# Pool-engine ordering in the banded-attention loop, and per-slot semaphores for the double-buffered linear-attention phase

A Trainium2 kernel in raw Bass, reviewed for correctness before it was run.

## The reference

~~~python
import numpy as np
import jax
import jax.numpy as jnp
def _softmax(x, axis=-1):
    return jax.nn.softmax(x, axis=axis)
def _gelu(x):
    return jax.nn.gelu(x, approximate=True)
def _silu(x):
    return jax.nn.silu(x)
def _sigmoid(x):
    return jax.nn.sigmoid(x)
def _layernorm(x, axis=-1, eps=1e-05):
    m = jnp.mean(x, axis=axis, keepdims=True)
    v = jnp.var(x, axis=axis, keepdims=True)
    return (x - m) / jnp.sqrt(v + eps)
def _scatter_add(tgt, idx, src, axis=0):
    return tgt.at[idx].add(src)
def _segment_sum(src, seg, n):
    return jax.ops.segment_sum(src, seg, n)
kernel_name = 'mk_hybrid_d1_jaxref_r8_e373a1'
def setup_inputs(seed: int=0):
    np.random.seed(seed)
    _w = jnp.asarray
    def _L0_attn_a_setup():
        import jax, jax.numpy as jnp
        import numpy as np
        B, T, E = (4, 128, 128)
        H, D = (16, 64)
        HID = H * D
        WINDOW = 32
        INF = 10000.0
        def _sin_cos_neg(seq_len, d):
            pos = jnp.arange(-seq_len + 1, seq_len, dtype=jnp.float32)
            freqs = jnp.arange(0, d, 2, dtype=jnp.float32)
            inv = 1.0 / 10000.0 ** (freqs / d)
            pe = pos[:, None] * inv[None, :]
            return jnp.concatenate([jnp.sin(pe), jnp.cos(pe)], axis=-1)
        key = jax.random.key(seed)
        ks = jax.random.split(key, 8)
        return {'x': jax.random.normal(ks[0], (B, T, E), jnp.float32), 'W_q': jax.random.normal(ks[1], (E, HID), jnp.float32) / np.sqrt(E), 'W_k': jax.random.normal(ks[2], (E, HID), jnp.float32) / np.sqrt(E), 'W_v': jax.random.normal(ks[3], (E, HID), jnp.float32) / np.sqrt(E), 'content_bias': 0.02 * jax.random.normal(ks[4], (H, D), jnp.float32), 'relative_bias': 0.02 * jax.random.normal(ks[5], (H, D), jnp.float32), 'W_rel': jax.random.normal(ks[6], (D, D), jnp.float32) / np.sqrt(D), 'b_rel': jnp.zeros((D,), jnp.float32), 'W_o': jax.random.normal(ks[7], (HID, E), jnp.float32) / np.sqrt(HID), 'b_o': jnp.zeros((E,), jnp.float32)}
    _L0_attn_a_in = _L0_attn_a_setup()
    def _L0_attn_b_setup():
        import jax, jax.numpy as jnp
        import numpy as np
        def apply_rope(x):
            b, h, n, d = x.shape
            half = d // 2
            freqs = jnp.arange(0, half, dtype=x.dtype) / half
            theta = 1.0 / 1250 ** freqs
            positions = jnp.arange(n, dtype=x.dtype)
            angles = positions[:, None] * theta[None, :]
            cos = jnp.cos(angles)[None, None, :, :]
            sin = jnp.sin(angles)[None, None, :, :]
            x1 = x[..., ::2]
            x2 = x[..., 1::2]
            r1 = x1 * cos - x2 * sin
            r2 = x1 * sin + x2 * cos
            return jnp.stack([r1, r2], axis=-1).reshape(b, h, n, d)
        key = jax.random.key(seed)
        ks = jax.random.split(key, 4)
        B, N, D = (2, 256, 128)
        x = jax.random.normal(ks[0], (B, N, D), dtype=jnp.float32)
        w_qkv = jax.random.normal(ks[1], (D, 3 * D), dtype=jnp.float32) * (1.0 / np.sqrt(D))
        b_qkv = jnp.zeros((3 * D,), dtype=jnp.float32)
        w_out = jax.random.normal(ks[2], (D, D), dtype=jnp.float32) * (1.0 / np.sqrt(D))
        b_out = jnp.zeros((D,), dtype=jnp.float32)
        return {'x': x, 'w_qkv': w_qkv, 'b_qkv': b_qkv, 'w_out': w_out, 'b_out': b_out}
    _L0_attn_b_in = _L0_attn_b_setup()
    def _L0_ffn_setup():
        import jax, jax.numpy as jnp
        import numpy as np
        DIM = 128
        def _reference_tuple_inner(x, W_r, W_k, W_v, mu_r, mu_k):
            B, T, C = x.shape
            x_prev = jnp.concatenate([jnp.zeros((B, 1, C), x.dtype), x[:, :-1, :]], axis=1)
            xr = mu_r * x + (1.0 - mu_r) * x_prev
            xk = mu_k * x + (1.0 - mu_k) * x_prev
            r = jax.nn.sigmoid(jnp.einsum('btc,dc->btd', xr, W_r))
            k = jnp.einsum('btc,dc->btd', xk, W_k)
            k_act = jnp.square(jax.nn.relu(k))
            out = r * jnp.einsum('btc,dc->btd', k_act, W_v)
            new_state = x[:, -1, :]
            return (out, new_state)
        key = jax.random.key(seed)
        ks = jax.random.split(key, 6)
        B, T, C = (8, 256, DIM)
        x = jax.random.normal(ks[0], (B, T, C), dtype=jnp.float32)
        s = 1.0 / np.sqrt(C)
        W_r = jax.random.uniform(ks[1], (C, C), jnp.float32, -s, s)
        W_k = jax.random.uniform(ks[2], (C, C), jnp.float32, -s, s)
        W_v = jax.random.uniform(ks[3], (C, C), jnp.float32, -s, s)
        mu_r = jax.random.uniform(ks[4], (C,), jnp.float32)
        mu_k = jax.random.uniform(ks[5], (C,), jnp.float32)
        return {'x': x, 'W_r': W_r, 'W_k': W_k, 'W_v': W_v, 'mu_r': mu_r, 'mu_k': mu_k}
    _L0_ffn_in = _L0_ffn_setup()
    _d = {'L0_attn_a_x': _L0_attn_a_in['x'], 'L0_attn_a_W_q': _L0_attn_a_in['W_q'], 'L0_attn_a_W_k': _L0_attn_a_in['W_k'], 'L0_attn_a_W_v': _L0_attn_a_in['W_v'], 'L0_attn_a_content_bias': _L0_attn_a_in['content_bias'], 'L0_attn_a_relative_bias': _L0_attn_a_in['relative_bias'], 'L0_attn_a_W_rel': _L0_attn_a_in['W_rel'], 'L0_attn_a_b_rel': _L0_attn_a_in['b_rel'], 'L0_attn_a_W_o': _L0_attn_a_in['W_o'], 'L0_attn_a_b_o': _L0_attn_a_in['b_o'], 'L0_attn_b_w_qkv': _L0_attn_b_in['w_qkv'], 'L0_attn_b_b_qkv': _L0_attn_b_in['b_qkv'], 'L0_attn_b_w_out': _L0_attn_b_in['w_out'], 'L0_attn_b_b_out': _L0_attn_b_in['b_out'], 'L0_ffn_W_r': _L0_ffn_in['W_r'], 'L0_ffn_W_k': _L0_ffn_in['W_k'], 'L0_ffn_W_v': _L0_ffn_in['W_v'], 'L0_ffn_mu_r': _L0_ffn_in['mu_r'], 'L0_ffn_mu_k': _L0_ffn_in['mu_k']}
    _x0 = _d['L0_attn_a_x']
    _d['L0_attn_a_x'] = jax.random.normal(jax.random.fold_in(jax.random.key(seed), 1), (2, 1024, 128), dtype=_x0.dtype)
    del _x0
    return _d
def reference(L0_attn_a_x, L0_attn_a_W_q, L0_attn_a_W_k, L0_attn_a_W_v, L0_attn_a_content_bias, L0_attn_a_relative_bias, L0_attn_a_W_rel, L0_attn_a_b_rel, L0_attn_a_W_o, L0_attn_a_b_o, L0_attn_b_w_qkv, L0_attn_b_b_qkv, L0_attn_b_w_out, L0_attn_b_b_out, L0_ffn_W_r, L0_ffn_W_k, L0_ffn_W_v, L0_ffn_mu_r, L0_ffn_mu_k):
    def _L0_attn_a_ref(x, W_q, W_k, W_v, content_bias, relative_bias, W_rel, b_rel, W_o, b_o):
        import jax, jax.numpy as jnp
        import numpy as np
        B, T, E = (4, 128, 128)
        H, D = (16, 64)
        HID = H * D
        WINDOW = 32
        INF = 10000.0
        def _sin_cos_neg(seq_len, d):
            pos = jnp.arange(-seq_len + 1, seq_len, dtype=jnp.float32)
            freqs = jnp.arange(0, d, 2, dtype=jnp.float32)
            inv = 1.0 / 10000.0 ** (freqs / d)
            pe = pos[:, None] * inv[None, :]
            return jnp.concatenate([jnp.sin(pe), jnp.cos(pe)], axis=-1)
        b, t, e = x.shape
        q = (x @ W_q).reshape(b, t, H, D)
        k = (x @ W_k).reshape(b, t, H, D)
        v = (x @ W_v).reshape(b, t, H, D)
        content_logits = jnp.einsum('bthd,bThd->bhtT', q + content_bias, k)
        enc = _sin_cos_neg(t, D)
        i = jnp.arange(t)
        idx = i[None, :] - i[:, None] + t - 1
        rel_keys = enc[idx] @ W_rel + b_rel
        relative_logits = jnp.einsum('bthd,Ttd->bhtT', q + relative_bias, rel_keys)
        attn = (content_logits + relative_logits) * (1.0 / jnp.sqrt(jnp.float32(HID)))
        band = (jnp.abs(i[:, None] - i[None, :]) <= WINDOW // 2).astype(attn.dtype)
        attn = attn + -INF * (1.0 - band)
        p = jax.nn.softmax(attn, axis=-1)
        out = jnp.einsum('bhtT,bThd->bthd', p, v).reshape(b, t, HID)
        return out @ W_o + b_o
    def _L0_attn_b_ref(x, w_qkv, b_qkv, w_out, b_out):
        import jax, jax.numpy as jnp
        import numpy as np
        def apply_rope(x):
            b, h, n, d = x.shape
            half = d // 2
            freqs = jnp.arange(0, half, dtype=x.dtype) / half
            theta = 1.0 / 1250 ** freqs
            positions = jnp.arange(n, dtype=x.dtype)
            angles = positions[:, None] * theta[None, :]
            cos = jnp.cos(angles)[None, None, :, :]
            sin = jnp.sin(angles)[None, None, :, :]
            x1 = x[..., ::2]
            x2 = x[..., 1::2]
            r1 = x1 * cos - x2 * sin
            r2 = x1 * sin + x2 * cos
            return jnp.stack([r1, r2], axis=-1).reshape(b, h, n, d)
        B, N, D = x.shape
        H = 16
        hd = D // H
        qkv = x @ w_qkv + b_qkv
        q, k, v = jnp.split(qkv, 3, axis=-1)
        to_heads = lambda t: t.reshape(B, N, H, hd).transpose(0, 2, 1, 3)
        q, k, v = (to_heads(q), to_heads(k), to_heads(v))
        q = jax.nn.elu(q) + 1
        k = jax.nn.elu(k) + 1
        rot_q = apply_rope(q)
        rot_k = apply_rope(k)
        attn_num = jnp.einsum('bhid,bhjd->bhij', rot_q, rot_k)
        attn_denom = jnp.einsum('bhid,bhjd->bhij', q, k)
        attn_weights = attn_num / attn_denom
        out = jnp.einsum('bhij,bhjd->bhid', attn_weights, v)
        out = out.transpose(0, 2, 1, 3).reshape(B, N, D)
        return out @ w_out + b_out
    def _L0_ffn_ref(x, W_r, W_k, W_v, mu_r, mu_k):
        import jax, jax.numpy as jnp
        import numpy as np
        DIM = 128
        def _reference_tuple_inner(x, W_r, W_k, W_v, mu_r, mu_k):
            B, T, C = x.shape
            x_prev = jnp.concatenate([jnp.zeros((B, 1, C), x.dtype), x[:, :-1, :]], axis=1)
            xr = mu_r * x + (1.0 - mu_r) * x_prev
            xk = mu_k * x + (1.0 - mu_k) * x_prev
            r = jax.nn.sigmoid(jnp.einsum('btc,dc->btd', xr, W_r))
            k = jnp.einsum('btc,dc->btd', xk, W_k)
            k_act = jnp.square(jax.nn.relu(k))
            out = r * jnp.einsum('btc,dc->btd', k_act, W_v)
            new_state = x[:, -1, :]
            return (out, new_state)
        return _reference_tuple_inner(x, W_r, W_k, W_v, mu_r, mu_k)[0]
    x = L0_attn_a_x
    x = x + _L0_attn_a_ref(_layernorm(x, axis=-1), L0_attn_a_W_q, L0_attn_a_W_k, L0_attn_a_W_v, L0_attn_a_content_bias, L0_attn_a_relative_bias, L0_attn_a_W_rel, L0_attn_a_b_rel, L0_attn_a_W_o, L0_attn_a_b_o)
    x = x + _L0_ffn_ref(_layernorm(x, axis=-1), L0_ffn_W_r, L0_ffn_W_k, L0_ffn_W_v, L0_ffn_mu_r, L0_ffn_mu_k)
    x = x + _L0_attn_b_ref(_layernorm(x, axis=-1), L0_attn_b_w_qkv, L0_attn_b_b_qkv, L0_attn_b_w_out, L0_attn_b_b_out)
    x = x + _L0_ffn_ref(_layernorm(x, axis=-1), L0_ffn_W_r, L0_ffn_W_k, L0_ffn_W_v, L0_ffn_mu_r, L0_ffn_mu_k)
    return x
_drawn_inputs = setup_inputs
def setup_inputs(seed=0):
    import zlib
    import numpy as np
    out = dict(_drawn_inputs(seed))
    spreads = {'L0_attn_a_b_rel': (0.0, 2.0),
     'L0_attn_a_b_o': (0.0, 0.1),
     'L0_attn_b_b_qkv': (0.0, 0.1),
     'L0_attn_b_b_out': (0.0, 0.8)}
    factors = {'L0_attn_a_content_bias': 22.086,
     'L0_attn_a_relative_bias': 35.051,
     'L0_attn_a_W_rel': 3.0,
     'L0_ffn_W_r': 2.705,
     'L0_ffn_mu_r': 6.001}
    for name, (base, spread) in spreads.items():
        noise = np.random.default_rng([zlib.crc32(name.encode()), seed]).standard_normal(out[name].shape)
        drawn = base * np.exp(spread * noise) if base else spread * noise
        out[name] = jnp.asarray(drawn.astype(out[name].dtype))
    for name, factor in factors.items():
        out[name] = (out[name] * factor).astype(out[name].dtype)
    return out
~~~

## The kernel before

This version failed with a data race:

~~~text
RaceCondition: Serialization hazard (Pool instruction with Q7 core 0 reading SBUF partitions 64-79 then Pool instruction with Q7 core 4 reading SBUF partitions 64-79): the earlier instruction is Pool instruction #12 and engine Pool is only synchronized with Pool instructions through #11 when the current instruction issues; two Q7 cores both reading, or both writing, the same 16 SBUF partitions at the same time can corrupt data and hang the Pool engine (seen on trn2 hardware). Make the Pool engine wait for the earlier instruction's completion before it issues the current one.
Earlier instruction:
I-341 :  PL TensorTensor wait:S[s_ps]>=R[Pool_tmp_329] out=[dt.float32@qt_set+132096:[[2048, 64], [1, 512]]] in=[dt.float32@arena_set+1061888:[[16384, 64], [1, 512]], dt.float32@arena_set+1062400:[[16384, 64], [1, 512]]] op=AluOpType.add 
Current instruction:
I-344 :  PL TensorTensor wait:S[mx_done]>=R[Pool_tmp_331] out=[dt.float32@arena_set+14336:[[16384, 128], [1, 512]]] in=[dt.float32@arena_set+14336:[[16384, 128], [1, 512]], dt.float32@mx_set:[[16, 128], [1, 8], [0, 64]]] op=AluOpType.subtract  update:S[sub_done]++1
~~~

Parts that the change does not touch are left out, as marked.

~~~python
from contextlib import ExitStack
import numpy as np
import concourse.bass as bass
from concourse import mybir
P = 128
E = 128
NB, NT = 2, 1024
BLK = NT // P
H, D = 16, 64
NP_ = H // 2
CH = 512
CB = CH // P
HALO = 16
SUB = 32
WIN = SUB + 2 * HALO
NW = CH // SUB
CK = CH + 2 * HALO
KH = CK // 2
SIDE = WIN
EDGE = HALO + SIDE
XC = CK + 2 * SIDE
NX = NW + 2
HB, DB = 16, 8
PARTS = 3
KROWS = PARTS * PARTS * DB
EPS = 1e-5
INF = 10000.0
SCALE = 1.0 / float(np.sqrt(np.float32(H * D)))
ALU = mybir.AluOpType
ACT = mybir.ActivationFunctionType
AX = mybir.AxisListType
# ... lines 32 to 58 left out
def layouts(i):
# ... lines 60 to 65 left out
    return {
# ... lines 67 to 73 left out
        "brel": np.tile(a["L0_attn_a_b_rel"], 2)[:, None],
# ... lines 75 to 80 left out
def program(nc, ins, out_dram, split_dram, rq_dram):
    ctx = ExitStack()
    with ctx:
        def sb(name, shape, dt=F32):
            return ctx.enter_context(nc.sbuf_tensor(name, shape, dt))
        def sem(name):
            return ctx.enter_context(nc.semaphore(name))
        ps = ctx.enter_context(nc.psum_tensor("ps", [P, 8, 512], F32))
# ... lines 89 to 163 left out
        rk = sb("rk", [P, NB * BLK, E])
        v_tok = sb("v_tok", [P, NB * BLK, E])
        parts = sb("parts", [P, 2, PARTS, CH], BF16)
        qs = wu[:].rearrange("p a g s d -> p (a g s d)").bitcast(BF16).rearrange("p (b h t) -> p b h t", b=2, h=2)
        ks = wvo[:].rearrange("p h e -> p (h e)").bitcast(BF16).rearrange("p (b h t) -> p b h t", b=2, h=2)
        rqx = qt[:].rearrange("p b h t -> p b (h t)")
        wf = xw[:].rearrange("p w e -> p (w e)")[:, 0:2 * 2 * BLK * DB * DB].rearrange("p (s h k a d) -> p s h k a d", s=2, h=2, k=BLK, a=DB)
        lbuf = kt[:].rearrange("p b h t -> p (b h t)")[:, 0:2 * NT].rearrange("p (b t) -> p b t", b=2)
        x_loaded, w_loaded, enc_loaded = sem("x_loaded"), sem("w_loaded"), sem("enc_loaded")
        cleared, small_ready, gap_ready = sem("cleared"), sem("small_ready"), sem("gap_ready")
        wu_ps, wu_ev, ub_ps, ub_ev, wvo_ps, wvo_ev = map(sem, ("wu_ps", "wu_ev", "ub_ps", "ub_ev", "wvo_ps", "wvo_ev"))
        st0, mv0, lnv0, rstd0, xn0, xt_ps, xt_ev = map(sem, ("st0", "mv0", "lnv0", "rstd0", "xn0", "xt_ps", "xt_ev"))
        names = ("xc_ready xw_ps xw_ev q_ps u_ps k_ps q_ev u_ev k_ev rot_done s_ps s_masked mx_done sub_done "
                 "exp_done sum_done rec_done norm_done pt_ps pt_ev pv_ps ze_ev zo_ev y_ps x1_done").split()
        (xc_ready, xw_ps, xw_ev, q_ps, u_ps, k_ps, q_ev, u_ev, k_ev, rot_done, s_ps, s_masked, mx_done, sub_done,
         exp_done, sum_done, rec_done, norm_done, pt_ps, pt_ev, pv_ps, ze_ev, zo_ev, y_ps, x1_done) = map(sem, names)
        ln = {k: {n: sem(f"{k}_{n}") for n in ("st", "mv", "lnv", "rstd", "xh", "t_ps", "t_ev")} for k in "fb"}
        names = "f_prev f_mix f_r_ps f_k_ps f_relu f_sq f_exp f_one f_sig f_v_ps f_gate f_out".split()
        f_prev, f_mix, f_r_ps, f_k_ps, f_relu, f_sq, f_exp, f_one, f_sig, f_v_ps, f_gate, f_out = map(sem, names)
        names = ("b_qkv_ps b_qkv b_min b_exp b_elu b_t1 b_t2 b_rot b_qk_t b_rq_t b_hi b_r1 b_mid b_lo b_rqt "
                 "parts_stored rq_stored").split()
        (b_qkv_ps, b_qkv, b_min, b_exp, b_elu, b_t1, b_t2, b_rot, b_qk_t, b_rq_t, b_hi, b_r1, b_mid, b_lo, b_rqt,
         parts_stored, rq_stored) = map(sem, names)
        names = "stack_in rqx_in wf_done den_act den_dve ln_done r_act r_dve r_free z_done g_done o_ps x3_done out_stored".split()
        (stack_in, rqx_in, wf_done, den_act, den_dve, ln_done, r_act, r_dve, r_free, z_done, g_done, o_ps, x3_done,
         out_stored) = map(sem, names)
        loads = [(ident, "ident"), (wq, "wq"), (wk, "wk"), (wq_t, "wq_t"), (wv_t, "wv_t"), (wo, "wo"), (rel, "rel"),
                 (cb_pair, "cb_pair"), (cb_t, "cb_t"), (rb_t, "rb_t"), (brel, "brel"), (bo, "bo"), (bout, "bout"),
                 (wr_t, "wr_t"), (wk_t, "wk_t"), (wv2_t, "wv2_t"), (mu, "mu"), (wqkv, "wqkv"), (bqkv, "bqkv"),
                 (wout, "wout"), (sin_q, "sin_q"), (cos_q, "cos_q"), (mask, "mask"), (rot_cos, "rot_cos"),
                 (rot_sin, "rot_sin")]
        W_ALL = 16 * len(loads)
        def zh_view(v, par):
            return zh[:, par::2, 2 * v * SUB:(2 * v + 2) * SUB].rearrange("p g (w t) -> p w g t", w=2)
        def ln_dve(d, n, k, src):
            s = ln[k]
            d.memset(idle[:, 0:1], 0.0)
            for blk in range(CB):
                ins_ = d.bn_stats(stat[:, blk, :], src(blk))
            ins_.then_inc(s["st"], 1)
            d.wait_ge(s["st"], n + 1)
# ... lines 205 to 210 left out
            for blk in range(CB):
                ins_ = d.tensor_scalar(xh[:, blk, :], src(blk), mv[:, blk, 0:1], rstd[:, blk:blk + 1], ALU.subtract, ALU.mult)
            ins_.then_inc(s["xh"], 1)
        def ln_act(a, n, k):
# ... lines 215 to 237 left out
        def ffn_act(a, n, b, hf):
# ... lines 239 to 247 left out
            a.activation(fe[:], ps[:, 5, :], ACT.Exp, scale=-1.0).then_inc(f_exp, 1)
        def ffn_dve(d, n, b, hf, src, res, dst):
            ln_dve(d, n, "f", src)
            d.wait_ge(ln["f"]["t_ev"], n + 1)
            cur = fx[:, bass.ds(b, 1), bass.ds(hf * CH + 1, CH)].rearrange("p a t -> p (a t)")
            prev = fx[:, bass.ds(b, 1), bass.ds(hf * CH, CH)].rearrange("p a t -> p (a t)")
            for k in (1, 0):
                d.tensor_scalar(fprev[:, k, :], prev, mu_rest[:, k:k + 1], None, ALU.mult).then_inc(f_prev, 1)
            for m, k in enumerate((1, 0)):
                d.wait_ge(f_prev, n * 2 + m + 1)
                d.scalar_tensor_tensor(fmix[:, k, :], cur, mu[:, k:k + 1], fprev[:, k, :], ALU.mult, ALU.add).then_inc(f_mix, 1)
            d.wait_ge(f_exp, n + 1)
            d.tensor_scalar(fs[:], fe[:], 1.0, None, ALU.add).then_inc(f_one, 1)
            d.wait_ge(f_one, n + 1)
            d.reciprocal(fo[:], fs[:]).then_inc(f_sig, 1)
            d.wait_ge(f_sig, n + 1)
            d.wait_ge(f_v_ps, n + 1)
            d.tensor_tensor(fs[:], ps[:, 7, :], fo[:], ALU.mult).then_inc(f_gate, 1)
            d.wait_ge(f_gate, n + 1)
            d.tensor_tensor(dst, fs[:].rearrange("p (k e) -> p k e", e=E), res, ALU.add).then_inc(f_out, 1)
        block = ctx.enter_context(nc.Block())
        @block.sync
        def _(sp):
            sp.dma_start(x_tok[:], ins["x"]).then_inc(x_loaded, 16)
            for dst, name in loads:
                src = ins[name]
                sp.dma_start(dst[:] if not isinstance(dst, bass.AP) else dst, src).then_inc(w_loaded, 16)
            for buf in range(2):
                sp.dma_start(kt[D:P, buf, 0, :], ins["enc_k"]).then_inc(enc_loaded, 16)
                sp.dma_start(kt[0:D, buf, 1, :], ins["enc_k"]).then_inc(enc_loaded, 16)
            with sp.Fori(0, NB) as b:
                with sp.Fori(0, NT // CH) as hf:
                    c = b * 2 + hf
                    sp.wait_ge(b_lo, c * 2 + 2)
                    for w in range(2):
                        sp.dma_start(split_dram[w, bass.ds(b, 1), :, :, bass.ds(hf * CH, CH)].rearrange("a s p t -> p (a s) t"),
                                     parts[:, w]).then_inc(parts_stored, 16)
                    sp.wait_ge(b_rqt, c + 1)
                    sp.dma_start(rq_dram[bass.ds(b, 1), :, bass.ds(hf * CH, CH)].rearrange("a p t -> p (a t)"),
                                 rqt[:]).then_inc(rq_stored, 16)
            sp.wait_ge(parts_stored, 2 * 16 * NB * (NT // CH))
            sp.wait_ge(rq_stored, 16 * NB * (NT // CH))
            with sp.Fori(0, NB) as b:
                with sp.Fori(0, NP_ // 2) as pp:
                    for s in range(2):
                        it = b * NP_ + pp * 2
                        sp.wait_ge(z_done, it)
                        sp.wait_ge(g_done, it)
                        for h in range(2):
                            row = (pp * 4 + (2 * s + h)) * DB
                            for side, dst in ((0, qs), (1, ks)):
                                src = split_dram[side, bass.ds(b, 1), :, bass.ds(row, DB), :].rearrange("a s p t -> (a s) p t")
                                if side == 0:
                                    src = src.unsqueeze(1).broadcast_to([PARTS, PARTS, DB, NT])
                                else:
                                    src = src.unsqueeze(0).broadcast_to([PARTS, PARTS, DB, NT])
                                for part in range(PARTS):
                                    sp.dma_start(dst[part * PARTS * DB:(part + 1) * PARTS * DB, s, h, :],
                                                 src[part]).then_inc(stack_in, 16)
                        src = rq_dram[bass.ds(b, 1), bass.ds(pp * 32 + 16 * s, 16), :].rearrange("a p t -> (a p) t")
                        sp.dma_start(rqx[:, s, :], src.unsqueeze(1).broadcast_to([16, DB, NT])).then_inc(rqx_in, 16)
                with sp.Fori(0, NT // CH) as hf:
                    n = b * 2 + hf
                    sp.wait_ge(f_out, n + 5)
                    sp.dma_start(out_dram[bass.ds(n, 1)].rearrange("a p k e -> p (a k) e"), x_out[:]).then_inc(out_stored, 16)
            sp.wait_ge(out_stored, 16 * NB * (NT // CH))
        @block.gpsimd
        def _(pool):
            g = nc.gpsimd
            g.memset(xT[:, :, 0:EDGE], 0.0).then_inc(cleared, 1)
            g.memset(xT[:, :, EDGE + NT:], 0.0).then_inc(cleared, 1)
            g.memset(fx[:, :, 0:1], 0.0).then_inc(cleared, 1)
            g.memset(ones[:], 1.0).then_inc(cleared, 1)
            with g.Fori(0, NB) as b:
                with g.Fori(0, NT // CH) as hf:
                    c = b * 2 + hf
                    def rot_add(p):
                        g.wait_ge(u_ev, c * NP_ + p + 1)
                        if p >= 2:
                            g.wait_ge(s_ps, c * NP_ + p - 1)
                        else:
                            g.wait_ge(s_ps, c * NP_)
                        g.tensor_tensor(qt[D:P, p % 2, 0, :], turn[D:P, p % 2, 0, :], turn[D:P, p % 2, 1, :], ALU.add)
                        g.tensor_tensor(qt[0:D, p % 2, 1, :], turn[0:D, p % 2, 0, :], turn[0:D, p % 2, 1, :],
                                        ALU.add).then_inc(rot_done, 1)
                    def sub_max(p):
                        v = sm[:, p % 2].rearrange("p k h w -> p (k h) w")
                        g.wait_ge(mx_done, c * NP_ + p + 1)
                        g.tensor_tensor(v, v, mx[:, p % 2].unsqueeze(2).broadcast_to([P, CB * 2, WIN]),
                                        ALU.subtract).then_inc(sub_done, 1)
                    def norm(p):
                        v = pr[:, p % 2].rearrange("p k h w -> p (k h) w")
                        g.wait_ge(rec_done, c * NP_ + p + 1)
                        g.tensor_tensor(v, v, rtot[:, p % 2].unsqueeze(2).broadcast_to([P, CB * 2, WIN]),
                                        ALU.mult).then_inc(norm_done, 1)
                    rot_add(0)
                    for p in range(NP_ + 1):
                        if p >= 1:
                            sub_max(p - 1)
                        if p + 1 < NP_:
                            rot_add(p + 1)
                        if p >= 1:
                            norm(p - 1)
                    g.wait_ge(b_elu, c + 1)
                    blocks = bass.ds(hf * CB, CB)
                    src = qkv[:].rearrange("p k (h d) -> p k h d", d=DB)
                    t1 = fmix[:].rearrange("p a (k n) -> p (a k n)", k=2).rearrange("p (k h d) -> p k h d", k=CB, d=DB)
                    t2 = fprev[:].rearrange("p a (k n) -> p (a k n)", k=2).rearrange("p (k h d) -> p k h d", k=CB, d=DB)
                    NH2 = 2 * HB
                    wide = lambda t, lo: t.unsqueeze(2).broadcast_to([P, CB, NH2, lo])
                    g.tensor_tensor(t1, src, wide(rot_cos[:, blocks, :], DB), ALU.mult).then_inc(b_t1, 1)
                    for odd in range(2):
                        ins_ = g.tensor_tensor(t2[:, :, :, odd::2], src[:, :, :, 1 - odd::2],
                                               wide(rot_sin[:, blocks, odd::2], DB // 2), ALU.mult)
                    ins_.then_inc(b_t2, 1)
                    g.wait_ge(b_t1, c + 1)
                    g.wait_ge(b_t2, c + 1)
                    g.tensor_tensor(rq[:].rearrange("p k (h d) -> p k h d", d=DB), t1[:, :, 0:HB], t2[:, :, 0:HB], ALU.add)
                    g.tensor_tensor(rk[:, bass.ds(c * CB, CB), :].rearrange("p k (h d) -> p k h d", d=DB),
                                    t1[:, :, HB:], t2[:, :, HB:], ALU.add).then_inc(b_rot, 1)
            g.wait_ge(b_rot, NB * (NT // CH))
            g.wait_ge(b_qkv, NB * (NT // CH))
            with g.Fori(0, NB) as b:
                with g.Fori(0, NP_ // 2) as pp:
                    for s in range(2):
                        g.wait_ge(z_done, b * NP_ + pp * 2)
                        for h in range(2):
                            at = bass.ds((pp * 4 + (2 * s + h)) * DB, DB)
                            keys = bass.ds(b * BLK, BLK)
                            ins_ = g.tensor_tensor(wf[:, s, h], rk[:, keys, at].unsqueeze(3).broadcast_to([P, BLK, DB, DB]),
                                                   v_tok[:, keys, at].unsqueeze(2).broadcast_to([P, BLK, DB, DB]), ALU.mult)
                        ins_.then_inc(wf_done, 1)
        @block.tensor
        def _(pe):
            t = nc.tensor
            t.wait_ge(w_loaded, W_ALL)
            for k in range(4):
                for q4 in range(4):
# ... lines 386 to 412 left out
            t.wait_ge(enc_loaded, 64)
            t.wait_ge(cleared, 4)
            t.wait_ge(wvo_ev, 4)
            t.wait_ge(xt_ev, 4)
            with t.Fori(0, NB) as b:
                with t.Fori(0, NT // CH) as hf:
                    c = b * 2 + hf
                    def proj(p):
                        t.wait_ge(q_ev, c * NP_ + p)
                        t.matmul(ps[:, 0, :], wq[:, p * P:(p + 1) * P], xc[:, EDGE:EDGE + CH], start=True, stop=True).then_inc(q_ps, 1)
                        t.wait_ge(u_ev, c * NP_ + p)
                        for k in range(2):
                            mm = t.matmul(ps[:, 1 + k, :], wu[:, k, p].rearrange("p a d -> p (a d)"), xc[:, EDGE:EDGE + CH],
                                          start=True, stop=True)
                        mm.then_inc(u_ps, 1)
                        t.wait_ge(k_ev, c * NP_ + p)
                        for k in range(2):
                            mm = t.matmul(ps[:, 3 + k, 0:KH], wk[:, p * P:(p + 1) * P], xc[:, SIDE + k * KH:SIDE + (k + 1) * KH],
                                          start=True, stop=True)
                        mm.then_inc(k_ps, 1)
                    def scores(p):
                        t.wait_ge(q_ev, c * NP_ + p + 1)
                        t.wait_ge(k_ev, c * NP_ + p + 1)
                        t.wait_ge(rot_done, c * NP_ + p + 1)
                        t.wait_ge(s_masked, c * NP_ + max(p - 1, 0))
                        for blk in range(CB):
                            for par in range(2):
                                for j in range(P // SUB):
                                    q0 = blk * P + j * SUB
                                    mm = t.matmul(ps[j * SUB:(j + 1) * SUB, 5 + p % 2, (blk * 2 + par) * WIN:(blk * 2 + par + 1) * WIN],
                                                  qt[:, p % 2, par, q0:q0 + SUB], kt[:, p % 2, par, q0:q0 + WIN],
                                                  start=True, stop=True)
                        mm.then_inc(s_ps, 1)
                    def turn_probs(p):
                        t.wait_ge(norm_done, c * NP_ + p + 1)
# ... lines 448 to 450 left out
                        mm.then_inc(pt_ps, 1)
                    t.wait_ge(xc_ready, c + 1)
                    t.wait_ge(b_qkv, c)
                    t.wait_ge(x1_done, c)
                    for k in range(NX):
                        mm = t.transpose(ps[:, k // 4, (k % 4) * P:(k % 4 + 1) * P], xc[:, k * SUB:k * SUB + P], ident[:])
                        if k % 4 == 3 or k == NX - 1:
                            mm.then_inc(xw_ps, 1)
                    t.wait_ge(xw_ev, c * 5 + 5)
                    t.wait_ge(b_rqt, c)
                    t.wait_ge(b_hi, 2 * c)
# ... lines 462 to 470 left out
                    t.wait_ge(pt_ev, c * NP_ + NP_)
                    t.wait_ge(q_ev, c * NP_ + NP_)
                    t.wait_ge(u_ev, c * NP_ + NP_)
                    t.wait_ge(k_ev, c * NP_ + NP_)
                    for v in range(NW // 2):
                        for par in range(2):
# ... lines 477 to 504 left out
                    for side in range(2):
                        for blk in range(CB):
                            mm = t.transpose(ps[:, 6 + side, blk * P:(blk + 1) * P], qkv[:, blk, side * E:(side + 1) * E], ident[:])
                        mm.then_inc(b_qk_t, 1)
                    t.wait_ge(b_rot, c + 1)
                    for blk in range(CB):
                        mm = t.transpose(ps[:, 5, blk * P:(blk + 1) * P], rq[:, blk, :], ident[:])
# ... lines 512 to 514 left out
            with t.Fori(0, NB) as b:
                with t.Fori(0, NP_ // 2) as pp:
                    for s in range(2):
                        it = b * NP_ + pp * 2 + s
                        def den(gi, k):
                            h, jb = gi % 2, gi // 2
# ... lines 521 to 524 left out
                        def den_a(n):
                            gi = 4 * (n // 3) + n % 3
                            if n >= 2:
                                t.wait_ge(ln_done, it * 12 + n - 1)
                            else:
                                t.wait_ge(ln_done, it * 12)
                            den(gi, 2 * (n % 2)).then_inc(den_act, 1)
                        def den_d(m):
                            t.wait_ge(r_dve, it * 4 + m)
                            den(4 * m + 3, 4).then_inc(den_dve, 1)
                        def z(jb):
                            m = jb // 2
                            t.wait_ge(r_act, it * 12 + 3 * m + (2 if jb % 2 == 0 else 3))
                            if jb % 2:
                                t.wait_ge(r_dve, it * 4 + m + 1)
                            for ih in range(2):
                                for h in range(2):
                                    mm = t.matmul(ps[D * h:D * (h + 1), 6 + ih, :], wf[:, s, h, jb].rearrange("p a d -> p (a d)"),
                                                  r_buf[:, 4 * (m % 2) + 2 * (jb % 2) + h, ih * 512:(ih + 1) * 512],
                                                  start=(jb == 0), stop=(jb == BLK - 1))
                            return mm
                        t.wait_ge(x3_done, b)
                        t.wait_ge(f_gate, b * 2 + 4)
                        t.wait_ge(stack_in, it * 192 + 192)
                        for m in range(4):
                            den_d(m)
                            den_a(3 * m)
                            if m:
                                z(2 * m - 2)
                            den_a(3 * m + 1)
                            den_a(3 * m + 2)
                            if m:
                                z(2 * m - 1).then_inc(r_free, 1)
                            else:
                                t.wait_ge(wf_done, it + 1)
                                t.wait_ge(g_done, it)
                        z(6)
                        z(7).then_inc(z_done, 1)
                t.wait_ge(g_done, b * NP_ + NP_)
                t.wait_ge(ln_done, b * 96 + 96)
                for blk in range(BLK):
                    dst = ps[:, blk // CB, (blk % CB) * P:(blk % CB + 1) * P]
                    for p in range(NP_):
                        t.matmul(dst, g_all[:, p, blk * P:(blk + 1) * P], wout[:, p, :], start=(p == 0), stop=False)
                    mm = t.matmul(dst, ones[:], bout[:], start=False, stop=True)
                mm.then_inc(o_ps, 1)
                with t.Fori(0, NT // CH) as hf:
                    ffn_pe(t, b * 2 + hf + 4)
        @block.scalar
        def _(act):
            a = nc.scalar
            for k in range(4):
                a.wait_ge(wu_ps, k + 1)
                src = ps[:, k, :].rearrange("p (g s w d) -> p g s w d", g=2, s=2, w=2)
                for w in range(2):
                    ins_ = a.copy(wu[:, w, 2 * k:2 * k + 2], src[:, :, :, w, :])
                ins_.then_inc(wu_ev, 1)
            a.wait_ge(mv0, 1)
# ... lines 583 to 592 left out
            with a.Fori(0, NB) as b:
                with a.Fori(0, NT // CH) as hf:
                    c = b * 2 + hf
                    def evac_proj(p):
                        a.wait_ge(q_ps, c * NP_ + p + 1)
                        a.wait_ge(s_ps, c * NP_ + max(p - 1, 0))
                        a.activation(qt[0:D, p % 2, 0, :], ps[0:D, 0, :], ACT.Identity, bias=cb_pair[0:D, p:p + 1])
                        a.activation(qt[D:P, p % 2, 1, :], ps[D:P, 0, :], ACT.Identity, bias=cb_pair[D:P, p:p + 1]).then_inc(q_ev, 1)
                        a.wait_ge(k_ps, c * NP_ + p + 1)
                        for par in range(2):
                            rows = slice(D * par, D * par + D)
                            ins_ = a.activation(kt[rows, p % 2, par, :].rearrange("p (a t) -> p a t", a=2), ps[rows, 3:5, 0:KH],
                                                ACT.Identity, bias=brel[rows, 0:1])
                        ins_.then_inc(k_ev, 1)
                    def exp_s(p):
                        a.wait_ge(sub_done, c * NP_ + p + 1)
                        a.wait_ge(pt_ps, c * NP_ + max(p - 1, 0))
                        a.activation(pr[:, p % 2], sm[:, p % 2], ACT.Exp, scale=SCALE).then_inc(exp_done, 1)
                    def evac_probs(p):
                        a.wait_ge(pt_ps, c * NP_ + p + 1)
                        if p == 0:
                            a.wait_ge(rq_stored, c * 16)
                            a.wait_ge(b_rot, c)
                            a.wait_ge(b_lo, c * 2)
                        a.copy(pt[:, p, :], ps[:, 7, :]).then_inc(pt_ev, 1)
                    for k in range(5):
                        a.wait_ge(xw_ps, c * 5 + k + 1)
                        a.wait_ge(pv_ps, c * 16)
                        n = min(4, NX - 4 * k)
                        a.copy(xw[:, 4 * k:4 * k + n, :], ps[:, k, 0:n * E].rearrange("p (w e) -> p w e", w=n)).then_inc(xw_ev, 1)
                    evac_proj(0)
                    for p in range(NP_ + 1):
# ... lines 625 to 650 left out
            with a.Fori(0, NB) as b:
                with a.Fori(0, NP_ // 2) as pp:
                    for s in range(2):
                        it = b * NP_ + pp * 2 + s
                        def log(n):
                            a.wait_ge(den_act, it * 12 + n + 1)
                            if n >= 2:
                                a.wait_ge(r_act, it * 12 + n - 1)
                            else:
                                a.wait_ge(r_act, it * 12)
                            a.activation(lbuf[:, n % 2, :], ps[:, 2 * (n % 2):2 * (n % 2) + 2, :].rearrange("p a t -> p (a t)"),
                                         ACT.Ln).then_inc(ln_done, 1)
                        def inv(n):
                            m = n // 3
                            a.wait_ge(ln_done, it * 12 + n + 1)
                            if m >= 2:
                                a.wait_ge(r_free, it * 3 + m - 1)
                            else:
                                a.wait_ge(z_done, it)
                            a.activation(r_buf[:, 4 * (m % 2) + n % 3, :], lbuf[:, n % 2, :], ACT.Exp, scale=-1.0).then_inc(r_act, 1)
                        log(0)
                        for n in range(12):
                            if n + 1 < 12:
                                log(n + 1)
                            inv(n)
                with a.Fori(0, NT // CH) as hf:
                    ffn_act(a, b * 2 + hf + 4, b, hf)
        @block.vector
        def _(dve):
            d = nc.vector
            d.memset(eps[:], EPS).then_inc(small_ready, 1)
# ... lines 682 to 691 left out
            d.tensor_tensor(bias_gap[:], rb_t[:], cb_t[:], ALU.subtract).then_inc(gap_ready, 1)
            d.tensor_copy(brel_wide[:], brel[0:D, 0:1].broadcast_to([D, P])).then_inc(gap_ready, 1)
            d.tensor_scalar(mu_rest[:], mu[:], -1.0, 1.0, ALU.mult, ALU.add).then_inc(small_ready, 1)
            d.wait_ge(ub_ps, 1)
            for w in range(2):
                src = ps[:, 4, w * H:(w + 1) * H].rearrange("p (g two) -> p g two", two=2)
                d.tensor_copy(u_bias[0:D, w, :], src[0:D, :, 1])
                ins_ = d.tensor_copy(u_bias[D:P, w, :], src[D:P, :, 0])
            ins_.then_inc(ub_ev, 2)
# ... lines 701 to 708 left out
            d.wait_ge(small_ready, 2)
            d.wait_ge(cleared, 4)
            d.wait_ge(xt_ev, 4)
            with d.Fori(0, NB) as b:
                with d.Fori(0, NT // CH) as hf:
                    c = b * 2 + hf
                    def rotate(p):
                        d.wait_ge(u_ps, c * NP_ + p + 1)
                        d.wait_ge(rot_done, c * NP_ + max(p - 1, 0))
                        d.scalar_tensor_tensor(turn[:, p % 2, 0, :], ps[:, 1, :], u_bias[:, 0, p:p + 1], sin_q[:], ALU.add, ALU.mult)
                        d.scalar_tensor_tensor(turn[:, p % 2, 1, :], ps[:, 2, :], u_bias[:, 1, p:p + 1], cos_q[:],
                                               ALU.add, ALU.mult).then_inc(u_ev, 1)
                    def mask_max(p):
                        d.wait_ge(s_ps, c * NP_ + p + 1)
                        d.wait_ge(exp_done, c * NP_ + max(p - 1, 0))
                        src = ps[:, 5 + p % 2, :].rearrange("p (k h w) -> p k h w", h=2, w=WIN)
                        for par in range(2):
                            ins_ = d.scalar_tensor_tensor(sm[:, p % 2, :, par, :], src[:, :, par, :], head_const[:, 2 * p + par:2 * p + par + 1],
                                                          mask[:, bass.ds(hf, 1)].rearrange("p a k w -> p (a k) w"), ALU.add, ALU.add)
                        ins_.then_inc(s_masked, 1)
                        d.wait_ge(s_masked, c * NP_ + p + 1)
                        d.tensor_reduce(mx[:, p % 2, :], sm[:, p % 2].rearrange("p k h w -> p (k h) w"), AX.X, ALU.max).then_inc(mx_done, 1)
                    def total(p):
                        d.wait_ge(exp_done, c * NP_ + p + 1)
                        d.tensor_reduce(tot[:, p % 2, :], pr[:, p % 2].rearrange("p k h w -> p (k h) w"), AX.X, ALU.add).then_inc(sum_done, 1)
                        d.wait_ge(sum_done, c * NP_ + p + 1)
                        d.wait_ge(norm_done, c * NP_ + max(p - 1, 0))
                        d.reciprocal(rtot[:, p % 2, :], tot[:, p % 2, :]).then_inc(rec_done, 1)
                    d.wait_ge(k_ps, c * NP_)
                    d.tensor_copy(xc[:], xT[:, bass.ds(b, 1), bass.ds(hf * CH, XC)].rearrange("p a t -> p (a t)")).then_inc(xc_ready, 1)
                    rotate(0)
                    for p in range(NP_ + 1):
# ... lines 741 to 751 left out
                    d.tensor_tensor(x1[:], ps[:, 4, :].rearrange("p (k e) -> p k e", e=E), x_tok[:, bass.ds(c * CB, CB), :],
                                    ALU.add).then_inc(x1_done, 1)
                    d.wait_ge(x1_done, c + 1)
                    ffn_dve(d, c, b, hf, lambda k: x1[:, k, :], x1[:], x_mid[:, bass.ds(c * CB, CB), :])
                    d.wait_ge(f_out, c + 1)
                    ln_dve(d, c, "b", lambda k: x_mid[:, bass.ds(c * CB + k, 1), :].rearrange("p a e -> p (a e)"))
                    d.wait_ge(b_qkv_ps, c + 1)
                    bias = lambda lo, hi: bqkv[:, lo:hi].unsqueeze(1).broadcast_to([P, CB, hi - lo])
                    d.tensor_tensor(qkv[:], ps[:, 0:CB, 0:2 * E], bias(0, 2 * E), ALU.add)
                    d.tensor_tensor(v_tok[:, bass.ds(c * CB, CB), :], ps[:, 0:CB, 2 * E:3 * E], bias(2 * E, 3 * E), ALU.add).then_inc(b_qkv, 1)
                    d.wait_ge(b_qkv, c + 1)
                    d.tensor_scalar(qk_neg[:], qkv[:], 0.0, None, ALU.min).then_inc(b_min, 1)
                    d.wait_ge(b_exp, c + 1)
                    d.scalar_tensor_tensor(qkv[:].rearrange("p k n -> p (k n)"), qkv[:].rearrange("p k n -> p (k n)"), 0.0,
                                           qk_neg[:].rearrange("p k n -> p (k n)"), ALU.max, ALU.add).then_inc(b_elu, 1)
                    for side in range(2):
                        d.wait_ge(b_hi, c * 2 + side + 1)
                        d.tensor_tensor(rest[:, side, :], ps[:, 6 + side, :], parts[:, side, 0, :], ALU.subtract).then_inc(b_r1, 1)
                    for side in range(2):
                        d.wait_ge(b_mid, c * 2 + side + 1)
                        d.wait_ge(b_r1, c * 2 + side + 1)
                        d.tensor_tensor(parts[:, side, 2, :], rest[:, side, :], parts[:, side, 1, :], ALU.subtract).then_inc(b_lo, 1)
            with d.Fori(0, NB) as b:
                with d.Fori(0, NP_ // 2) as pp:
                    for s in range(2):
                        it = b * NP_ + pp * 2 + s
                        for m in range(4):
                            d.wait_ge(den_dve, it * 4 + m + 1)
                            if m >= 2:
                                d.wait_ge(r_free, it * 3 + m - 1)
                            else:
                                d.wait_ge(z_done, it)
                            d.reciprocal(r_buf[:, 4 * (m % 2) + 3, :], ps[:, 4:6, :].rearrange("p a t -> p (a t)")).then_inc(r_dve, 1)
                        d.wait_ge(z_done, it + 1)
                        d.wait_ge(rqx_in, it * 16 + 16)
                        d.wait_ge(o_ps, b)
                        d.tensor_tensor(g_all[:, bass.ds(pp * 2 + s, 1), :].rearrange("p a t -> p (a t)"),
                                        ps[:, 6:8, :].rearrange("p a t -> p (a t)"), rqx[:, s, :], ALU.mult).then_inc(g_done, 1)
                d.wait_ge(o_ps, b + 1)
                x_b = x_mid[:, bass.ds(b * BLK, BLK), :]
                d.tensor_tensor(x_b, ps[:, 0:2, :].rearrange("p a (k e) -> p (a k) e", e=E), x_b, ALU.add).then_inc(x3_done, 1)
                with d.Fori(0, NT // CH) as hf:
                    n = b * 2 + hf
                    d.wait_ge(x3_done, b + 1)
                    d.wait_ge(out_stored, n * 16)
                    ffn_dve(d, n + 4, b, hf, lambda k: x_mid[:, bass.ds(n * CB + k, 1), :].rearrange("p a e -> p (a e)"),
                            x_mid[:, bass.ds(n * CB, CB), :], x_out[:])
def kernel(**inputs):
    import concourse.bacc as bacc
    from concourse.bass_utils import run_bass_kernel_spmd
# ... lines 802 to 805 left out
    ins = {k: nc.dram_tensor(f"in_{k}", v.shape, mybir.dt.from_np(v.dtype), kind="ExternalInput").ap() for k, v in arrays.items()}
    out = nc.dram_tensor("out", [NB * NT // CH, P, CB, E], F32, kind="ExternalOutput").ap()
    split = nc.dram_tensor("split_parts", [2, NB, PARTS, P, NT], BF16, kind="Internal").ap()
    rq = nc.dram_tensor("rotated_q", [NB, P, NT], F32, kind="Internal").ap()
    program(nc, ins, out, split, rq)
    r = run_bass_kernel_spmd(nc, [named], core_ids=[0])
    got = np.asarray(r.results[0]["out"])
    return got.transpose(0, 2, 1, 3).reshape(NB, NT, E)
~~~

## The change

The kernel runs banded attention, two channel-mix layers and a linear-attention layer on one core with hand-placed semaphores. This version makes GpSimd wait for its own earlier work whenever consecutive Pool instructions map the Q7 cores onto partitions differently: the half-partition rotation adds that start at partition 64, and the full 128-partition subtract and normalise. It also splits `stack_in`, `rqx_in`, `z_done` and `g_done` into one semaphore per buffer slot `s`. Each slot's loads and releases are then counted alone, and a slot can be prefetched as soon as its own previous use has ended.

~~~diff
--- before.py
+++ after.py
@@ -172,22 +172,22 @@
         x_loaded, w_loaded, enc_loaded = sem("x_loaded"), sem("w_loaded"), sem("enc_loaded")
         cleared, small_ready, gap_ready = sem("cleared"), sem("small_ready"), sem("gap_ready")
         wu_ps, wu_ev, ub_ps, ub_ev, wvo_ps, wvo_ev = map(sem, ("wu_ps", "wu_ev", "ub_ps", "ub_ev", "wvo_ps", "wvo_ev"))
         st0, mv0, lnv0, rstd0, xn0, xt_ps, xt_ev = map(sem, ("st0", "mv0", "lnv0", "rstd0", "xn0", "xt_ps", "xt_ev"))
-        names = ("xc_ready xw_ps xw_ev q_ps u_ps k_ps q_ev u_ev k_ev rot_done s_ps s_masked mx_done sub_done "
+        names = ("xc_ready xw_ps xw_ev q_ps u_ps k_ps q_ev u_ev k_ev rot_half rot_done s_ps s_masked mx_done sub_done "
                  "exp_done sum_done rec_done norm_done pt_ps pt_ev pv_ps ze_ev zo_ev y_ps x1_done").split()
-        (xc_ready, xw_ps, xw_ev, q_ps, u_ps, k_ps, q_ev, u_ev, k_ev, rot_done, s_ps, s_masked, mx_done, sub_done,
+        (xc_ready, xw_ps, xw_ev, q_ps, u_ps, k_ps, q_ev, u_ev, k_ev, rot_half, rot_done, s_ps, s_masked, mx_done, sub_done,
          exp_done, sum_done, rec_done, norm_done, pt_ps, pt_ev, pv_ps, ze_ev, zo_ev, y_ps, x1_done) = map(sem, names)
         ln = {k: {n: sem(f"{k}_{n}") for n in ("st", "mv", "lnv", "rstd", "xh", "t_ps", "t_ev")} for k in "fb"}
         names = "f_prev f_mix f_r_ps f_k_ps f_relu f_sq f_exp f_one f_sig f_v_ps f_gate f_out".split()
         f_prev, f_mix, f_r_ps, f_k_ps, f_relu, f_sq, f_exp, f_one, f_sig, f_v_ps, f_gate, f_out = map(sem, names)
         names = ("b_qkv_ps b_qkv b_min b_exp b_elu b_t1 b_t2 b_rot b_qk_t b_rq_t b_hi b_r1 b_mid b_lo b_rqt "
                  "parts_stored rq_stored").split()
         (b_qkv_ps, b_qkv, b_min, b_exp, b_elu, b_t1, b_t2, b_rot, b_qk_t, b_rq_t, b_hi, b_r1, b_mid, b_lo, b_rqt,
          parts_stored, rq_stored) = map(sem, names)
-        names = "stack_in rqx_in wf_done den_act den_dve ln_done r_act r_dve r_free z_done g_done o_ps x3_done out_stored".split()
-        (stack_in, rqx_in, wf_done, den_act, den_dve, ln_done, r_act, r_dve, r_free, z_done, g_done, o_ps, x3_done,
-         out_stored) = map(sem, names)
+        names = "wf_done den_act den_dve ln_done r_act r_dve r_free o_ps x3_done out_stored".split()
+        (wf_done, den_act, den_dve, ln_done, r_act, r_dve, r_free, o_ps, x3_done, out_stored) = map(sem, names)
+        stack_in, rqx_in, z_done, g_done = ([sem(f"{n}{s}") for s in range(2)] for n in ("stack_in", "rqx_in", "z_done", "g_done"))
         loads = [(ident, "ident"), (wq, "wq"), (wk, "wk"), (wq_t, "wq_t"), (wv_t, "wv_t"), (wo, "wo"), (rel, "rel"),
                  (cb_pair, "cb_pair"), (cb_t, "cb_t"), (rb_t, "rb_t"), (brel, "brel"), (bo, "bo"), (bout, "bout"),
                  (wr_t, "wr_t"), (wk_t, "wk_t"), (wv2_t, "wv2_t"), (mu, "mu"), (wqkv, "wqkv"), (bqkv, "bqkv"),
                  (wout, "wout"), (sin_q, "sin_q"), (cos_q, "cos_q"), (mask, "mask"), (rot_cos, "rot_cos"),
@@ -289,11 +289,10 @@
             sp.wait_ge(rq_stored, 16 * NB * (NT // CH))
             with sp.Fori(0, NB) as b:
                 with sp.Fori(0, NP_ // 2) as pp:
                     for s in range(2):
-                        it = b * NP_ + pp * 2
-                        sp.wait_ge(z_done, it)
-                        sp.wait_ge(g_done, it)
+                        sp.wait_ge(z_done[s], b * (NP_ // 2) + pp)
+                        sp.wait_ge(g_done[s], b * (NP_ // 2) + pp)
                         for h in range(2):
                             row = (pp * 4 + (2 * s + h)) * DB
                             for side, dst in ((0, qs), (1, ks)):
                                 src = split_dram[side, bass.ds(b, 1), :, bass.ds(row, DB), :].rearrange("a s p t -> (a s) p t")
@@ -302,11 +301,11 @@
                                 else:
                                     src = src.unsqueeze(0).broadcast_to([PARTS, PARTS, DB, NT])
                                 for part in range(PARTS):
                                     sp.dma_start(dst[part * PARTS * DB:(part + 1) * PARTS * DB, s, h, :],
-                                                 src[part]).then_inc(stack_in, 16)
+                                                 src[part]).then_inc(stack_in[s], 16)
                         src = rq_dram[bass.ds(b, 1), bass.ds(pp * 32 + 16 * s, 16), :].rearrange("a p t -> (a p) t")
-                        sp.dma_start(rqx[:, s, :], src.unsqueeze(1).broadcast_to([16, DB, NT])).then_inc(rqx_in, 16)
+                        sp.dma_start(rqx[:, s, :], src.unsqueeze(1).broadcast_to([16, DB, NT])).then_inc(rqx_in[s], 16)
                 with sp.Fori(0, NT // CH) as hf:
                     n = b * 2 + hf
                     sp.wait_ge(f_out, n + 5)
                     sp.dma_start(out_dram[bass.ds(n, 1)].rearrange("a p k e -> p (a k) e"), x_out[:]).then_inc(out_stored, 16)
@@ -317,8 +316,9 @@
             g.memset(xT[:, :, 0:EDGE], 0.0).then_inc(cleared, 1)
             g.memset(xT[:, :, EDGE + NT:], 0.0).then_inc(cleared, 1)
             g.memset(fx[:, :, 0:1], 0.0).then_inc(cleared, 1)
             g.memset(ones[:], 1.0).then_inc(cleared, 1)
+            g.wait_ge(cleared, 4)
             with g.Fori(0, NB) as b:
                 with g.Fori(0, NT // CH) as hf:
                     c = b * 2 + hf
                     def rot_add(p):
@@ -326,21 +326,30 @@
                         if p >= 2:
                             g.wait_ge(s_ps, c * NP_ + p - 1)
                         else:
                             g.wait_ge(s_ps, c * NP_)
-                        g.tensor_tensor(qt[D:P, p % 2, 0, :], turn[D:P, p % 2, 0, :], turn[D:P, p % 2, 1, :], ALU.add)
+                        if p == 1:
+                            g.wait_ge(rot_done, c * NP_ + 1)
+                        elif p >= 2:
+                            g.wait_ge(sub_done, c * NP_ + p - 1)
+                        g.tensor_tensor(qt[D:P, p % 2, 0, :], turn[D:P, p % 2, 0, :], turn[D:P, p % 2, 1, :],
+                                        ALU.add).then_inc(rot_half, 1)
+                        g.wait_ge(rot_half, c * NP_ + p + 1)
                         g.tensor_tensor(qt[0:D, p % 2, 1, :], turn[0:D, p % 2, 0, :], turn[0:D, p % 2, 1, :],
                                         ALU.add).then_inc(rot_done, 1)
                     def sub_max(p):
                         v = sm[:, p % 2].rearrange("p k h w -> p (k h) w")
                         g.wait_ge(mx_done, c * NP_ + p + 1)
+                        g.wait_ge(rot_done, c * NP_ + min(p + 2, NP_))
                         g.tensor_tensor(v, v, mx[:, p % 2].unsqueeze(2).broadcast_to([P, CB * 2, WIN]),
                                         ALU.subtract).then_inc(sub_done, 1)
                     def norm(p):
                         v = pr[:, p % 2].rearrange("p k h w -> p (k h) w")
                         g.wait_ge(rec_done, c * NP_ + p + 1)
+                        g.wait_ge(rot_done, c * NP_ + min(p + 3, NP_))
                         g.tensor_tensor(v, v, rtot[:, p % 2].unsqueeze(2).broadcast_to([P, CB * 2, WIN]),
                                         ALU.mult).then_inc(norm_done, 1)
+                    g.wait_ge(b_rot, c)
                     rot_add(0)
                     for p in range(NP_ + 1):
                         if p >= 1:
                             sub_max(p - 1)
@@ -369,9 +378,9 @@
             g.wait_ge(b_qkv, NB * (NT // CH))
             with g.Fori(0, NB) as b:
                 with g.Fori(0, NP_ // 2) as pp:
                     for s in range(2):
-                        g.wait_ge(z_done, b * NP_ + pp * 2)
+                        g.wait_ge(z_done[s], b * (NP_ // 2) + pp)
                         for h in range(2):
                             at = bass.ds((pp * 4 + (2 * s + h)) * DB, DB)
                             keys = bass.ds(b * BLK, BLK)
                             ins_ = g.tensor_tensor(wf[:, s, h], rk[:, keys, at].unsqueeze(3).broadcast_to([P, BLK, DB, DB]),
@@ -544,9 +553,9 @@
                                                   start=(jb == 0), stop=(jb == BLK - 1))
                             return mm
                         t.wait_ge(x3_done, b)
                         t.wait_ge(f_gate, b * 2 + 4)
-                        t.wait_ge(stack_in, it * 192 + 192)
+                        t.wait_ge(stack_in[s], (b * (NP_ // 2) + pp) * 192 + 192)
                         for m in range(4):
                             den_d(m)
                             den_a(3 * m)
                             if m:
@@ -556,12 +565,12 @@
                             if m:
                                 z(2 * m - 1).then_inc(r_free, 1)
                             else:
                                 t.wait_ge(wf_done, it + 1)
-                                t.wait_ge(g_done, it)
+                                t.wait_ge(g_done[1 - s], b * (NP_ // 2) + pp + s)
                         z(6)
-                        z(7).then_inc(z_done, 1)
-                t.wait_ge(g_done, b * NP_ + NP_)
+                        z(7).then_inc(z_done[s], 1)
+                t.wait_ge(g_done[1], (b + 1) * (NP_ // 2))
                 t.wait_ge(ln_done, b * 96 + 96)
                 for blk in range(BLK):
                     dst = ps[:, blk // CB, (blk % CB) * P:(blk % CB + 1) * P]
                     for p in range(NP_):
@@ -665,9 +674,9 @@
                             a.wait_ge(ln_done, it * 12 + n + 1)
                             if m >= 2:
                                 a.wait_ge(r_free, it * 3 + m - 1)
                             else:
-                                a.wait_ge(z_done, it)
+                                a.wait_ge(z_done[1 - s], b * (NP_ // 2) + pp + s)
                             a.activation(r_buf[:, 4 * (m % 2) + n % 3, :], lbuf[:, n % 2, :], ACT.Exp, scale=-1.0).then_inc(r_act, 1)
                         log(0)
                         for n in range(12):
                             if n + 1 < 12:
@@ -779,15 +788,15 @@
                             d.wait_ge(den_dve, it * 4 + m + 1)
                             if m >= 2:
                                 d.wait_ge(r_free, it * 3 + m - 1)
                             else:
-                                d.wait_ge(z_done, it)
+                                d.wait_ge(z_done[1 - s], b * (NP_ // 2) + pp + s)
                             d.reciprocal(r_buf[:, 4 * (m % 2) + 3, :], ps[:, 4:6, :].rearrange("p a t -> p (a t)")).then_inc(r_dve, 1)
-                        d.wait_ge(z_done, it + 1)
-                        d.wait_ge(rqx_in, it * 16 + 16)
+                        d.wait_ge(z_done[s], b * (NP_ // 2) + pp + 1)
+                        d.wait_ge(rqx_in[s], (b * (NP_ // 2) + pp) * 16 + 16)
                         d.wait_ge(o_ps, b)
                         d.tensor_tensor(g_all[:, bass.ds(pp * 2 + s, 1), :].rearrange("p a t -> p (a t)"),
-                                        ps[:, 6:8, :].rearrange("p a t -> p (a t)"), rqx[:, s, :], ALU.mult).then_inc(g_done, 1)
+                                        ps[:, 6:8, :].rearrange("p a t -> p (a t)"), rqx[:, s, :], ALU.mult).then_inc(g_done[s], 1)
                 d.wait_ge(o_ps, b + 1)
                 x_b = x_mid[:, bass.ds(b * BLK, BLK), :]
                 d.tensor_tensor(x_b, ps[:, 0:2, :].rearrange("p a (k e) -> p (a k) e", e=E), x_b, ALU.add).then_inc(x3_done, 1)
                 with d.Fori(0, NT // CH) as hf:
~~~

## The check

The check is the build for the chip, then a run in the instruction-level simulator with its race detector on. The run must end, and the outputs must be finite and agree with the reference within bounds. The ways it can end:

A. it passes
B. a data race: two accesses to the same memory (SBUF, PSUM or DRAM) that nothing orders, a PSUM bank conflict among them
C. a semaphore race: a wait that different increments can meet, or an increment or clear that is not ordered with a wait and can change what the wait sees
D. deadlock or hang: instructions wait on each other for ever, whether the build finds the cycle, the simulator stops, or the run times out
E. NaN or inf turns up in an output or on the way
F. wrong values: finite, but they differ from the reference by more than the check allows
G. a read of memory that was never written or still holds another tile's data, or an access out of bounds
H. the build refuses the kernel: no space, an operand or instruction that the hardware rules do not allow, or a check of the builder such as low-precision accumulation
I. the chip stops the program with an error

## The review, before the run

**Pool core mapping (the reported fault).** The Trainium skill's GPSIMD Engine Reference says consecutive Pool instructions are no barrier between the Q7 cores. Only `qt[D:P, ...]` in `rot_add` starts at partition 64 (core 0 on 64-79). All other visible Pool work starts at 0. Each switch of mapping needs a completed wait.

- Before the loop, `g.wait_ge(cleared, 4)` covers the memsets. Each chunk starts with `g.wait_ge(b_rot, c)`, and `b_rot` sits on the last Pool instruction of the previous chunk.
- In trip p, `sub_max(p-1)` follows p+1 rotations (0..p) and waits for `min((p-1)+2, 8)` = p+1. `norm(p-1)` follows p+2 rotations and waits for `min((p-1)+3, 8)`. At p=7 and p=8 both clamp to 8, the number issued.
- `rot_add(p)` with p>=2 waits for `sub_done >= c*8+p-1`, which is `sub_max(p-2)`, issued just before. `norm(p-3)` precedes that subtract in Pool order, so it is covered. The old message's "synchronized through #11" fits such prefix counting.
- `rot_add(1)` waits for `rot_done >= c*8+1`. `rot_half` is raised once per p and waited at `c*8+p+1`, so `rot_done` covers both halves.
- The tail (`t1`, `t2`, `rq`, `rk`) and `wf` use the full mapping after `rot_done = c*8+8`.

Every added wait targets work already issued on Pool, so no new cross-engine cycle arises.

**Split DMA semaphores.** Per slot and trip there are 2 heads × 2 sides × 3 parts = 12 DMAs, 192 counts. PE waits `(b*4+pp)*192+192`. The next DMAs on that semaphore wait for `z_done[s] >= b*4+pp`, which follows that PE wait, so counts cannot mix. `rqx_in[s]` is one DMA of 16 per trip, and its successor waits for `g_done[s]`. With the old shared counter both slots were in flight on one semaphore, which the Trainium skill's DMA: Bandwidth & Descriptors page warns against.

**`z_done` / `g_done` cross-slot waits.** `z_done[1 - s] >= b*4+pp+s` means the previous iteration. For s=0 it asks slot 1 for j completions (trip j-1); for s=1 it asks slot 0 for j+1 (same trip). That protects the halves of `r_buf` written at m=0 and m=1; m=2 and m=3 still use `r_free`. `g_done[1 - s]` protects PSUM banks 6-7 before `z(0)`. The last wait, `g_done[1] >= (b+1)*4`, is DVE's last product of that b.

**Prefetch.** `qs`, `ks`, `rqx` and `wf` are all indexed by `s`, so loading slot 0 while PE uses slot 1 touches other bytes. `wu` and `wvo` each give 4096 bf16 per partition, matching 2×2×1024. Phase 1 use of the aliased memory ends before `parts_stored` and `rq_stored` let SP load.

**PSUM.** Banks 0-3 go to ACT (guarded by `ln_done`), 4-5 to DVE (`r_dve`), 6-7 to z (`g_done`, and `f_gate >= b*2+4`). The output projection waits for `ln_done >= b*96+96` = 12×8 per b.

**Deadlock.** PE issues `den_a(3m)` before `z(2m-2)`, so ACT's `log(n+1)` before `inv(n)` can proceed. SP's stores wait for `f_out >= n+5`, raised without later loads.

**Build.** About 106 semaphores against the 256 on the core, of which some are reserved. All visible uses of the four split names are indexed; a hidden scalar use would fail to build, but the diff appears complete.

**Numerics.** No arithmetic changes.

**Least trust.** The previous run stopped at an early `sub_max`, so the later chunks and the whole linear-attention phase were not exercised by it. Some waits there are in omitted lines, notably ACT's reuse of `parts` against `parts_stored`. A latent race or wrong value could surface there.

A 0.66, B 0.15, C 0.04, D 0.03, E 0.02, F 0.06, G 0.02, H 0.01, I 0.01.

Forecast: A.

## The result

The version passed the check.

## Why

The run passed with the race detector on, so no unordered pair was reported and the values were within bounds. The trace below explains why the riskiest places hold.

**Upper-half add, then full-width subtract.** The earlier report pairs an add on 64 partitions from partition 64 with a subtract on 128 partitions. Core 0 serves partitions 64-79 in the first and core 4 serves them in the second. The subtract's only wait was on `mx_done`. That wait reaches back through `mask_max` (`s_ps`) and `scores` to `t.wait_ge(rot_done, c * NP_ + p + 1)`, so it covers `rot_add(p)`. For p up to 6, Pool had already issued `rot_add(p + 1)`, which that chain does not reach.

The new line `g.wait_ge(rot_done, c * NP_ + min(p + 2, NP_))` covers it. A bound of `p + 1` would add nothing to the old chain. Without the clamp, `sub_max(7)` would wait for `c*8+9`, a rotation that the same Pool stream issues only in the next chunk, or never in the last one, and Pool would hang. Neither slip was run.

**Normalise.** Up to p=5, `norm(p)` follows `rot_add(p + 2)`; its wait is `min(p + 3, NP_)`. From p=5 on it stays at 8, the number of rotations per chunk.

**Full width, then upper half.** `rot_add(p)` for p>=2 comes directly after `sub_max(p - 2)`. It waits for `sub_done` at `c * NP_ + p - 1`, which that subtract raises. The normalise before it is earlier in Pool order and is covered with it. The start of a chunk waits for `b_rot`, which is on the last Pool instruction of the chunk before.

**Loads by slot.** Each trip puts 2 × 2 × 3 = 12 DMAs on `stack_in[s]`, which is 192 counts, and PE waits for `(b * (NP_ // 2) + pp) * 192 + 192`. SP refills slot `s` only after `z_done[s]` shows the earlier use finished. PE raises that after passing its own wait, so only one batch at a time feeds the semaphore. The old code issued both slots under `z_done >= it`, so 24 DMAs shared one counter and slot 1's increments could help meet slot 0's wait. The earlier run reported the Pool fault, not this one.

**Buffers and banks.** SP fills `qs`, `ks` and `rqx` at index `s` after `z_done[s]` and `g_done[s]`, and Pool fills `wf[:, s]` after `z_done[s]`. Before `z(0)` overwrites banks 6 and 7, PE waits for `g_done[1 - s]` at `b * (NP_ // 2) + pp + s`. That is the preceding iteration's product: j for slot 0 and j+1 for slot 1 in trip j.

**Not settled.** No run leaves out a single added wait, so the pass does not show which are needed. By the core rule in the report, two half-width adds in a row clash on nothing: both use cores 0-3, on 64-127 and then on 0-63. The `rot_half` wait and the `p == 1` wait may therefore be spare. Some cross-slot waits may be too. PE issues an iteration's denominators after the previous `z(7)`, and `den_d(1)` already waits for a DVE reciprocal that follows the previous product. Whether the old shared DMA counters would have been reported was not run. Lines left out above are vouched for only by the pass.

## On a chip

No run on a chip is shown. The code forms most reciprocals as `Exp` of minus `Ln`, and the Trainium skill's "ScalarE: Activation LUTs" page measures `exp` off by up to 165 ULP on trn2 for inputs in [1, 2); nothing shown says whether the simulator reproduces that error. The Pool core clash is described in the tool message as seen on trn2 hardware, so the waits that keep two different cores off the same partitions matter there, but their effect on a chip was not run.

## The review in hindsight

The forecast was right. The deciding step was counting, trip by trip, how many rotations Pool had issued before each `sub_max` and `norm`, and checking that the clamped waits equal that number. The second was showing that a slot's next 12 DMAs cannot start before PE has passed the wait for the current 12.

One statement was looser than the code allows. "Each switch of mapping needs a completed wait" is too broad. The report's rule concerns two different cores on the same 16 partitions, and the two half-width adds use the same four cores on disjoint partitions.

"The previous run stopped at an early `sub_max`" fits the report, whose earlier instruction is only Pool instruction #12; its operands show an odd-slot upper-half add and an even-slot subtract. The review did not follow `mx_done` back to `rot_done`, which explains why the old wait covered one rotation too few. None of this affected the letter.

## What to carry to other kernels

When Pool instructions start at different partitions, work out which Q7 core serves which 16 partitions in each, and put a completion wait wherever a different core takes over the same partitions. Check how far an existing cross-engine wait really reaches: software pipelining can leave the newest issued instruction outside it. In unrolled pipelines, clamp such waits to the number actually issued. For double-buffered DMA, give each slot its own semaphore and check that the next batch on it cannot start before every consumer has passed its wait and finished reading the slot.
